# A change to a kernel

A Trainium2 kernel in Tile. Each change is traced through the code before it is run; then its result is given, and at the end why.

## The inputs

From the reference program:

~~~python
kernel_name = 'mk_seq_preln_d1_jaxref_r4_3f6865'
~~~

The reference program's inputs, by name, type and shape:

~~~text
L0_attn_x: float32 [8, 1024, 256]
L0_attn_Wq: float32 [256, 256]
L0_attn_bq: float32 [256]
L0_attn_Wk: float32 [256, 256]
L0_attn_bk: float32 [256]
L0_attn_Wv: float32 [256, 256]
L0_attn_bv: float32 [256]
L0_attn_Wo: float32 [256, 256]
L0_attn_bo: float32 [256]
L0_attn_dp_w1: float32 [256, 128]
L0_attn_dp_b1: float32 [128]
L0_attn_ln_g: float32 [128]
L0_attn_ln_b: float32 [128]
L0_attn_dp_w2: float32 [128, 1]
L0_attn_dp_b2: float32 [1]
L0_attn_g_w1: float32 [1, 16]
L0_attn_g_b1: float32 [16]
L0_attn_g_w2: float32 [16, 1]
L0_attn_g_b2: float32 [1]
L0_ffn_gate_w: float32 [8, 256]
L0_ffn_gate_bias: float32 [8]
L0_ffn_w1: float32 [8, 128, 256]
L0_ffn_w2: float32 [8, 256, 128]
L0_ffn_w3: float32 [8, 128, 256]
L0_ffn_shared_gate_w: float32 [256, 256]
L0_ffn_shared_up_w: float32 [256, 256]
L0_ffn_shared_down_w: float32 [256, 256]
~~~

## The kernel

This version passes the check below. Parts that the changes do not touch are left out, as marked.

~~~python
from collections import deque
from contextlib import ExitStack
import concourse.bass as bass
import concourse.tile as tile
from concourse import mybir
from concourse._compat import with_exitstack
from concourse.masks import make_identity
F32 = mybir.dt.float32
F32R = mybir.dt.float32r
BF16 = mybir.dt.bfloat16
I32 = mybir.dt.int32
AF = mybir.ActivationFunctionType
ALU = mybir.AluOpType
AX = mybir.AxisListType
# ... lines 15 to 21 stand in the diff
NG, HG, HP = 4, 4, 32
NT = S // P
KC = E // P
H1 = 128
GH = 16
NE, FF, SH = 8, 128, 256
# ... lines 28 to 39 stand in the diff
NP3 = 3
# ... lines 41 to 46 stand in the diff
for _n, _k in _VEC:
    VEC[_n] = (NVEC, NVEC + _k)
    NVEC += _k
@with_exitstack
def layer_kernel(ctx: ExitStack, tc: tile.TileContext, x, wqk, bqk, wvh, wo, vec,
                 gate_w, we, out):
    nc = tc.nc
    const = ctx.enter_context(tc.tile_pool(name="const", bufs=1))
    stat = ctx.enter_context(tc.tile_pool(name="stat", bufs=2))
    dram = ctx.enter_context(tc.tile_pool(name="dram", bufs=1, space=DRAM))
    ident = const.tile([P, P], F32, name="ident")
    make_identity(nc, ident)
    nhalf = const.tile([P, NT], F32, name="nhalf")
    nc.gpsimd.memset(nhalf, -0.5)
    before = const.tile([P, NE, NE], F32, name="before")
    nc.gpsimd.memset(before, 1.0)
    nc.gpsimd.affine_select(out=before, in_=before, pattern=[[1, NE], [-1, NE]],
                            compare_op=ALU.is_gt, fill=0.0, base=0, channel_multiplier=0)
    def rows(ap):
        return ap.rearrange("(c p) m -> p c m", p=P)
    def half(ap, m):
        b, hf = divmod(m, 2)
        return ap[b, hf * HB : (hf + 1) * HB, :].rearrange("(t p) e -> p t e", p=P)
    vec_sb = const.tile([P, NVEC], F32, name="vec_sb")
    nc.scalar.dma_start(vec_sb, vec.partition_broadcast(P))
    def par(name):
        a, z = VEC[name]
        return vec_sb[:, a:z]
    def moments(src, n, name, tag, pool):
        st = stat.tile([P, n, 6], F32, name=f"st_{name}", tag="st")
        mv = stat.tile([P, n, 2], F32, name=f"mv_{name}", tag="mv")
        for t in range(n):
            nc.vector.bn_stats(st[:, t, :], src[:, t, :])
        for t in range(n):
            nc.vector.bn_aggr(mv[:, t, :], st[:, t, :])
        ss = pool.tile([P, 2, n], F32, name=f"ss_{name}", tag=tag)
        nc.vector.tensor_scalar(ss[:, 0], mv[:, :, 1], EPS, None, ALU.add)
        nc.gpsimd.tensor_tensor(ss[:, 0], ss[:, 0], nhalf[:, :n], ALU.pow)
        nc.vector.scalar_tensor_tensor(ss[:, 1], mv[:, :, 0], -1.0, ss[:, 0], ALU.mult, ALU.mult)
        return ss
    def normed(dst, src, ss, t):
        nc.scalar.activation(dst, src, AF.Identity, bias=ss[:, 1, t : t + 1], scale=ss[:, 0, t : t + 1])
    def layer_norm(src, dst, n, name):
        ss = moments(src, n, name, "ss", stat)
        for t in range(n):
            normed(dst[:, t, :], src[:, t, :], ss, t)
    def three(ps, w, x, n=KC):
        k = 0
        for c in range(n):
            (wh, wl), (xh, xl) = w(c), x(c)
            for a, v in ((wh, xh), (wh, xl), (wl, xh)):
                nc.tensor.matmul(ps, lhsT=a, rhs=v, start=(k == 0), stop=(k == 3 * n - 1))
                k += 1
    def cut(ps, pool, shape, name, tag):
        hi = pool.tile(shape, F32R, name=f"{name}_h", tag=f"{tag}_h")
        lo = pool.tile(shape, F32R, name=f"{name}_l", tag=f"{tag}_l")
# ... lines 103 to 120 stand in the diff
    nc.gpsimd.memset(maskw, 0.0)
    nc.gpsimd.affine_select(out=maskw, in_=maskw, pattern=[[-1, HB]], compare_op=ALU.is_ge,
                            fill=MASKED, base=HB - P, channel_multiplier=1)
    def split_weights(src, n, m, name):
        raw = exq.tile([P, n, m], F32, name=f"raw_{name}", tag="ex")
        nc.scalar.dma_start(raw, src)
        hi = acon.tile([P, n, m], F32R, name=f"hi_{name}")
        lo = acon.tile([P, n, m], F32R, name=f"lo_{name}")
        nc.scalar.copy(hi, raw)
        nc.gpsimd.tensor_tensor(lo, raw, hi.bitcast(F32), ALU.subtract)
        return hi, lo
    wqk_s = split_weights(rows(wqk), KC, 2 * E, "wqk")
    bqk_sb = acon.tile([P, 4], F32, name="bqk_sb")
    nc.scalar.dma_start(bqk_sb, bqk)
# ... lines 135 to 169 stand in the diff
    for q, k in zip(qst, kst):
        nc.vector.memset(q[KQ:], 0.0)
        nc.gpsimd.memset(k[KQ:], 1.0)
    vs = [acon.tile([P, NT, NH, DH + 1], F32, name=f"v{n}") for n in range(2)]
    for v in vs:
# ... lines 175 to 181 stand in the diff
        dr = stat.tile([P, NT], F32, name=f"dr_{b}", tag="dr")
        for hf in range(2):
            xb = one.tile([P, 4, E], F32, name=f"x_{b}_{hf}", tag="x")
            nc.sync.dma_start(xb, half(x, 2 * b + hf))
            yield
            layer_norm(xb, xb, 4, f"x{b}_{hf}")
            yield
            xh = one.tile([P, KC, HB], F32R, name=f"xh_{b}_{hf}", tag="xh")
            xl = one.tile([P, KC, HB], F32R, name=f"xl_{b}_{hf}", tag="xl")
            for c in range(KC):
                pt = ps_ms.tile([P, HB], F32, name=f"pt_{b}_{hf}_{c}", tag="ms")
                for t in range(4):
                    nc.tensor.transpose(pt[:, t * P : (t + 1) * P], xb[:, t, c * P : (c + 1) * P], ident)
                nc.scalar.copy(xh[:, c, :], pt)
                nc.vector.tensor_tensor(xl[:, c, :], pt, xh[:, c, :].bitcast(F32), ALU.subtract)
                yield
            for j in (2, 0, 3, 1):
                col = slice(j * P, (j + 1) * P)
                pp = ps_ms.tile([P, HB], F32, name=f"pp_{b}_{hf}_{j}", tag="ms")
                three(pp, lambda c: (wqk_s[0][:, c, col], wqk_s[1][:, c, col]),
                      lambda c: (xh[:, c, :], xl[:, c, :]), KC)
                pr = two.tile([P, NP3, HB], BF16, name=f"pr_{b}_{hf}_{j}", tag="pr")
                rest = one.tile([P, HB], F32, name=f"rest_{b}_{hf}_{j}", tag="rest")
                bias = bqk_sb[:, j : j + 1]
                nc.scalar.activation(pr[:, 0, :], pp, AF.Identity, bias=bias)
                nc.vector.scalar_tensor_tensor(rest, pp, bias, pr[:, 0, :], ALU.add, ALU.subtract)
                nc.scalar.copy(pr[:, 1, :], rest)
                nc.gpsimd.tensor_tensor(pr[:, 2, :], rest, pr[:, 1, :], ALU.subtract)
# ... lines 210 to 215 left out
                pv = ps_ms.tile([P, E + H1], F32, name=f"pv_{b}_{n}", tag="ms")
# ... lines 217 to 223 left out
            def wide(name):
# ... lines 225 to 234 left out
        def small(name):
            return par(name).unsqueeze(1).broadcast_to([P, NT, GH])
# ... lines 237 to 243 left out
        nc.scalar.activation(gate, gate, AF.Tanh, bias=par("g_b2"))
# ... lines 245 to 252 left out
    def load(b, g):
        qs, ks = stacks(b, g)
        r = slice((g % 2) * HG * DH, (g % 2 + 1) * HG * DH)
        for dst, part, j in ((ks, KPART, 2 + g // 2), (qs, QPART, g // 2)):
            src = parts_of[b][j][r].rearrange("(i d) k s -> d k i s", d=DH)
            for n, k in enumerate(part):
                nc.scalar.dma_start(dst[n * DH : (n + 1) * DH], src[:, k])
    def maxima(b, g):
# ... lines 261 to 263 left out
        for t in range(NT):
# ... lines 265 to 274 left out
            for i in range(HG):
# ... lines 276 to 280 left out
                if (t % 4, i) == (3, HG - 1):
                    hf = t // 4
                    shift(b, g, hf, mx[:, :, 4 * hf : 4 * hf + 4], m2[:, :, 4 * hf : 4 * hf + 4])
                yield
    def shift(b, g, hf, mx, m2):
        qs, _ = stacks(b, g)
# ... lines 287 to 295 left out
        pt = ps_ms.tile([P, P], BF16, name=f"mt_{b}_{g}_{hf}", tag="ms")
# ... lines 297 to 302 left out
    def exponentials(b, g, qh, t, nxt):
# ... lines 304 to 306 left out
        ex = exq.tile([P, HG, HB], F32, name=f"ex_{b}_{g}_{qh}_{t}", tag="ex")
        for i in range(HG):
            sc = ps_ex.tile([P, HB], F32, name=f"sk_{b}_{g}_{qh}_{t}_{i}", tag="ex")
# ... lines 310 to 313 left out
        if c0 == t * P:
            nc.gpsimd.affine_select(out=ex[:, :, :P], in_=ex[:, :, :P], pattern=[[0, HG], [1, P]],
                                    compare_op=ALU.is_ge, fill=0.0, base=0, channel_multiplier=-1)
# ... lines 317 to 322 left out
    def normalise(b, g, qh):
# ... lines 324 to 326 left out
        if g == 0:
            o_of[b, qh] = one.tile([P, 4, NH, DH], F32, name=f"o_{b}_{qh}", tag=f"o{qh}")
        o = o_of[b, qh]
        pn = ps_ms.tile([P, 4, HG, HP], F32, name=f"pn_{b}_{g}_{qh}", tag="ms")
        for t in range(4):
            nc.tensor.transpose(pn[:, t], avs[:, t * P : (t + 1) * P], ident)
        rec = two.tile([P, 4, HG, 1], F32, name=f"rec_{b}_{g}_{qh}", tag="rec")
        nc.vector.reciprocal(rec, pn[:, :, :, 0:1])
        for t in range(4):
            nc.vector.tensor_tensor(o[:, t, g * HG : (g + 1) * HG, :], pn[:, t, :, 1 : DH + 1],
                                    rec[:, t].broadcast_to([P, HG, DH]), ALU.mult)
        yield
    def project(b):
        ss_of[b] = []
        for hf in range(2):
            xr = one.tile([P, 4, E], F32, name=f"xr_{b}_{hf}", tag="xr")
            nc.sync.dma_start(xr, half(x, 2 * b + hf))
            nc.gpsimd.tensor_tensor(xr, xr, par("bo").unsqueeze(1).broadcast_to([P, 4, E]), ALU.add)
            oT = one.tile([P, KC, HB], F32, name=f"oT_{b}_{hf}", tag="oT")
            o = o_of[b, hf].rearrange("p t h d -> p t (h d)")
            for c in range(KC):
                pt = ps_ms.tile([P, HB], F32, name=f"po_{b}_{hf}_{c}", tag="ms")
                for t in range(4):
                    nc.tensor.transpose(pt[:, t * P : (t + 1) * P], o[:, t, c * P : (c + 1) * P], ident)
                nc.scalar.copy(oT[:, c, :], pt)
            yield
            for t2 in range(2):
                po = ps_ms.tile([P, 2, E], F32, name=f"pw_{b}_{hf}_{t2}", tag="ms")
                for t in range(2):
                    tok = slice((2 * t2 + t) * P, (2 * t2 + t + 1) * P)
                    for c in range(KC):
                        nc.tensor.matmul(po[:, t, :], lhsT=oT[:, c, tok], rhs=wo_sb[:, c, :],
                                         start=(c == 0), stop=(c == KC - 1))
# ... lines 360 to 574 stand in the diff
    class Background:
        def __init__(self):
            self.queue = deque()
            self.pending = 0.0
        def add(self, gen, rate, first=False):
            (self.queue.appendleft if first else self.queue.append)((gen, rate))
        def step(self):
            if not self.queue:
                self.pending = 0.0
                return
            self.pending += self.queue[0][1]
            while self.pending >= 1 and self.queue:
                self.pending -= 1
                self.piece()
        def piece(self):
            try:
                next(self.queue[0][0])
            except StopIteration:
                self.queue.popleft()
# ... lines 594 to 600 stand in the diff
    load(0, 0)
    load(0, 1)
    run(maxima(0, 0))
    for k, (b, g) in enumerate(units):
        if g == 0 and b + 1 < B:
            far.add(prologue(b + 1), PROLOGUE_RATE)
        nxt = maxima(*units[k + 1]) if k + 1 < len(units) else iter(())
        late = deque()
        def weigh_next():
            qh, t, ex = late.popleft()
            weigh(b, g, qh, t, ex)
            if t == ORDER[qh][-1]:
                gen = normalise(b, g, qh)
                next(gen)
                near.add(gen, 1, True)
        for n, (qh, t) in enumerate(STEPS):
            late.append((qh, t, exponentials(b, g, qh, t, nxt)))
            if len(late) > LAG:
# ... lines 619 to 625 stand in the diff
                load(*units[k + 2])
        while late:
            weigh_next()
        run(nxt)
# ... lines 630 to 636 stand in the diff
    from concourse.bass_utils import run_bass_kernel_spmd
    def attn(name):
        return np.asarray(inputs["L0_attn_" + name])
    def ffn(name):
        return np.asarray(inputs["L0_ffn_" + name])
    vec = {k: (ffn(k) if k == "gate_bias" else attn(k)).reshape(-1) for k, _ in _VEC}
    w1, w3 = (np.concatenate([ffn(r), ffn("shared_" + s).reshape(-1, FF, E)]) for r, s in (("w1", "gate_w"), ("w3", "up_w")))
    w2 = np.concatenate([ffn("w2"), ffn("shared_down_w").reshape(E, -1, FF).transpose(1, 0, 2)])
    w13 = np.concatenate([w1.transpose(0, 2, 1), w3.transpose(0, 2, 1)], axis=2)
    arrays = {
        "x": attn("x"),
        "wqk": np.concatenate([attn("Wq"), attn("Wk")], axis=1),
        "bqk": np.concatenate([attn("bq"), attn("bk")]).reshape(4, P).T,
        "wvh": np.concatenate([attn("Wv"), attn("dp_w1")], axis=1),
        "wo": attn("Wo"),
        "vec": np.concatenate([vec[k] for k, _ in _VEC]),
        "gate_w": ffn("gate_w").T,
        "we": np.concatenate([w13.reshape(NX, KC, P, 2 * FF).transpose(0, 2, 1, 3).reshape(NX, P, KC * 2 * FF),
                              w2.transpose(0, 2, 1)], axis=2),
# ... lines 656 to 658 left out
    for name, a in arrays.items():
        a = np.ascontiguousarray(a)
        feed[f"in_{name}"] = a
        args.append(nc.dram_tensor(f"in_{name}", a.shape, mybir.dt.from_np(a.dtype), kind="ExternalInput").ap())
    args.append(nc.dram_tensor("out", (B, S, E), F32, kind="ExternalOutput").ap())
# ... lines 664 to 667 left out
~~~

## The check

Each version is built for the chip and then run in the instruction-level simulator with its race detector on. The run must end, and the outputs must be finite and agree with the reference within bounds. A version can fail by a data race, a semaphore race, a deadlock, NaN or inf, wrong values, a read of memory that it has not written, or a refusal by the build. The simulator fills memory that was never written with NaN and refuses most reads of bytes that still belong to an earlier tile. Tile gives a tile its slot at its first write; tiles of one tag take their slots in the order in which the code first writes them, while other ready work may be reordered; a deadlock over slots is found when the kernel is built.

## Change 1, to the kernel above

~~~diff
--- before.py
+++ after.py
@@ -15,7 +15,6 @@
 PSUM = bass.MemoryType.PSUM
 DRAM = bass.MemoryType.DRAM
 P = 128
-LOG_P = 7
 HB = 512
 B, S, E = 8, 1024, 256
 NH, DH = 16, 16
@@ -28,12 +27,13 @@
 EPS = 1e-5
 DATA = mybir.DependencyInfo(mybir.DependencyClass.Sync, mybir.DependencyReason.DATA)
 NX = NE + SH // FF
-SETTLE = 10
+GROUPS = ((0, 1, 2, 3), (4, 5), (6, 7))
+LOG_BS = 8
+BS = 1 << LOG_BS
+LOADS = 4
 LAG = 2
 PROLOGUE_RATE = 1.0
-FFN_RATE = 2.5
 WE = KC * 2 * FF + E
-NBLK = ((2 * S + NE * (P - 1)) // P + 1) // 2 * 2
 ORDER = ((0, 1, 2, 3), (4, 0, 5, 1, 6, 2, 7, 3))
 MASKED = -1e30
 LOWEST = -3e38
@@ -41,6 +41,8 @@
 QPART = (0, 0, 0, 1, 1, 2)
 KPART = (0, 1, 2, 0, 1, 0)
 KQ = len(QPART) * DH
+def nblk(g):
+    return (2 * S * len(GROUPS[g]) + NE * (BS - 1)) // BS
 _VEC = [("dp_b1", H1), ("ln_g", H1), ("ln_b", H1), ("dp_w2", H1), ("g_w1", GH), ("g_b1", GH),
         ("g_w2", GH), ("bo", E), ("bv", E), ("gate_bias", NE), ("dp_b2", 1), ("g_b2", 1)]
 VEC, NVEC = {}, 0
@@ -103,18 +105,20 @@
         nc.scalar.copy(hi, ps)
         nc.vector.tensor_tensor(lo, ps, hi.bitcast(F32), ALU.subtract)
         return hi, lo
-    acon = ctx.enter_context(tc.tile_pool(name="acon", bufs=1))
-    two = ctx.enter_context(tc.tile_pool(name="two", bufs=2))
-    exq = ctx.enter_context(tc.tile_pool(name="exq", bufs=3))
-    one = ctx.enter_context(tc.tile_pool(name="one", bufs=1))
-    fw = ctx.enter_context(tc.tile_pool(name="fw", bufs=2))
-    fx = ctx.enter_context(tc.tile_pool(name="fx", bufs=1))
-    fwt = ctx.enter_context(tc.tile_pool(name="fwt", bufs=3))
-    adr = ctx.enter_context(tc.tile_pool(name="adr", bufs=2, space=DRAM))
-    ps_ex = ctx.enter_context(tc.tile_pool(name="ps_ex", bufs=2, space=PSUM))
-    ps_mx = ctx.enter_context(tc.tile_pool(name="ps_mx", bufs=3, space=PSUM))
-    ps_av = ctx.enter_context(tc.tile_pool(name="ps_av", bufs=1, space=PSUM))
-    ps_ms = ctx.enter_context(tc.tile_pool(name="ps_ms", bufs=2, space=PSUM))
+    x1s = [dram.tile([NT, P, E], F32, name=f"x1_{b}") for b in range(B)]
+    xn_d = [dram.tile([nblk(g) * BS, E], F32, name=f"xn_d{g}") for g in range(len(GROUPS))]
+    y_d = [dram.tile([nblk(g) * BS, E], F32, name=f"y_d{g}") for g in range(len(GROUPS))]
+    ss_of = {}
+    att = ExitStack()
+    acon = att.enter_context(tc.tile_pool(name="acon", bufs=1))
+    two = att.enter_context(tc.tile_pool(name="two", bufs=2))
+    exq = att.enter_context(tc.tile_pool(name="exq", bufs=3))
+    one = att.enter_context(tc.tile_pool(name="one", bufs=1))
+    adr = att.enter_context(tc.tile_pool(name="adr", bufs=2, space=DRAM))
+    ps_ex = att.enter_context(tc.tile_pool(name="ps_ex", bufs=2, space=PSUM))
+    ps_mx = att.enter_context(tc.tile_pool(name="ps_mx", bufs=3, space=PSUM))
+    ps_av = att.enter_context(tc.tile_pool(name="ps_av", bufs=1, space=PSUM))
+    ps_ms = att.enter_context(tc.tile_pool(name="ps_ms", bufs=2, space=PSUM))
     ident_b = acon.tile([P, P], BF16, name="ident_b")
     make_identity(nc, ident_b)
     maskw = acon.tile([P, HB], BF16, name="maskw")
@@ -135,35 +139,6 @@
     wvh_s = split_weights(rows(wvh), KC, E + H1, "wvh")
     wo_sb = acon.tile([P, KC, E], F32, name="wo_sb")
     nc.scalar.dma_start(wo_sb, rows(wo))
-    gw_s = split_weights(rows(gate_w), KC, NE, "gw")
-    wtab = dram.tile([NX * P, 2, WE], F32, name="wtab")
-    for e in range(NX):
-        raw = exq.tile([P, WE], F32, name=f"raw_e{e}", tag="ex")
-        nc.scalar.dma_start(raw, we[e])
-        nc.gpsimd.tensor_scalar(raw[:, KC * 2 * FF :], raw[:, KC * 2 * FF :], 0.5, None, ALU.mult)
-        wt = fwt.tile([P, 2, WE], F32R, name=f"wt_e{e}", tag="wt")
-        nc.scalar.copy(wt[:, 0], raw)
-        nc.gpsimd.tensor_tensor(wt[:, 1], raw, wt[:, 0].bitcast(F32), ALU.subtract)
-        nc.scalar.dma_start(wtab[e * P : (e + 1) * P], wt.bitcast(F32))
-    earlier = acon.tile([P, P], BF16, name="earlier")
-    nc.gpsimd.memset(earlier, 1.0)
-    nc.gpsimd.affine_select(out=earlier, in_=earlier, pattern=[[1, P]], compare_op=ALU.is_gt, fill=0.0,
-                            base=0, channel_multiplier=-1)
-    ones = acon.tile([P, P], BF16, name="ones")
-    nc.gpsimd.memset(ones, 1.0)
-    starts = acon.tile([1, NBLK], F32, name="starts")
-    for j in range(NBLK):
-        nc.gpsimd.memset(starts[:, j : j + 1], float(j * P))
-    x1s = [dram.tile([NT, P, E], F32, name=f"x1_{b}") for b in range(B)]
-    xn_s = [dram.tile([NT, P, E], F32, name=f"xn_{b}") for b in range(B)]
-    xn_d = [dram.tile([NBLK * P, E], F32, name=f"xn_d{n}") for n in range(2)]
-    y_d = [dram.tile([NBLK * P, E], F32, name=f"y_d{n}") for n in range(2)]
-    zero = exq.tile([P, HG * HB], F32, name="zero", tag="ex")
-    nc.gpsimd.memset(zero, 0.0)
-    for d in xn_d:
-        for j in range(0, NBLK, 8):
-            n = min(8, NBLK - j)
-            nc.scalar.dma_start(d[j * P : (j + n) * P].rearrange("(p j) e -> p (j e)", p=P), zero[:, : n * E])
     NS = 3
     qst = [acon.tile([P, HG, S], BF16, name=f"qst{n}") for n in range(NS)]
     kst = [acon.tile([P, HG, S], BF16, name=f"kst{n}") for n in range(NS)]
@@ -175,7 +150,7 @@
         nc.gpsimd.memset(v[:, :, :, 0:1], 1.0)
     av = ps_av.tile([P, HB], F32, name="av")
     nc.vector.memset(av, 0.0)
-    parts_of, o_of, ss_of = {}, {}, {}
+    parts_of, o_of = {}, {}
     def prologue(b):
         parts_of[b] = [adr.tile([P, NP3, S], BF16, name=f"pd_{b}_{j}", tag=f"pd{j}") for j in range(4)]
         v = vs[b % 2]
@@ -360,215 +335,8 @@
                 nc.vector.tensor_tensor(xr[:, 2 * t2 : 2 * t2 + 2, :], xr[:, 2 * t2 : 2 * t2 + 2, :], po, ALU.add)
                 yield
             nc.sync.dma_start(x1s[b][4 * hf : 4 * hf + 4].rearrange("t p e -> p t e"), xr)
-            ss_of[b].append(moments(xr, 4, f"y{b}_{hf}", f"ssy{hf}", fw))
-            yield
-        ffn.add(shared(b), FFN_RATE)
-    def pair(tag, name):
-        return fw.tile([P, 2, E], F32, name=f"{tag}_{name}", tag=tag)
-    def turned(src, n, name, tag):
-        pt = ps_ms.tile([P, n, P], F32, name=f"pt_{name}", tag="ms")
-        for c in range(n):
-            nc.tensor.transpose(pt[:, c, :], src[:, c * P : (c + 1) * P], ident)
-        return cut(pt, fx if tag == "xt" else fw, [P, n, P], name, tag)
-    def hidden(xts, wts, name):
-        pg = ps_ms.tile([P, 2, 2, FF], F32, name=f"pg_{name}", tag="ms")
-        for k, (xt, wt) in enumerate(zip(xts, wts)):
-            w13 = wt[:, :, : KC * 2 * FF].rearrange("p k (c m) -> p k c m", c=KC)
-            three(pg[:, k], lambda c: (xt[0][:, c], xt[1][:, c]), lambda c: (w13[:, 0, c], w13[:, 1, c]))
-        th = fw.tile([P, 2, FF], F32, name=f"th_{name}", tag="th")
-        nc.scalar.activation(th, pg[:, :, 0], AF.Tanh, scale=0.5)
-        hd = fw.tile([P, 2, FF], F32, name=f"hd_{name}", tag="hd")
-        nc.vector.scalar_tensor_tensor(hd, th, 1.0, pg[:, :, 0], ALU.add, ALU.mult)
-        nc.vector.tensor_tensor(hd, hd, pg[:, :, 1], ALU.mult)
-        yield
-        return turned(hd.rearrange("p k m -> p (k m)"), 2, f"h{name}", "ht")
-    def expert(at, name):
-        wt = fwt.tile([P, 2, WE], F32R, name=f"wt_{name}", tag="wt")
-        nc.sync.dma_start(wt.bitcast(F32), wtab[at])
-        return wt
-    def chunked(xt, k):
-        return tuple(part[:, KC * k : KC * (k + 1)] for part in xt)
-    def two_tiles(ap, n):
-        return ap[n : n + 2].rearrange("t p e -> p t e")
-    def shared(b):
-        sig = fw.tile([P, NT, NE], F32, name=f"sig_{b}", tag="sig")
-        wts = [expert(slice((NE + k) * P, (NE + k + 1) * P), f"s{b}_{k}") for k in range(NX - NE)]
-        for n in range(0, NT, 2):
-            name = f"s{b}_{n}"
-            xr = pair("xr", name)
-            nc.sync.dma_start(xr, two_tiles(x1s[b], n))
-            yield
-            xn = pair("xn", name)
-            for t in range(2):
-                normed(xn[:, t], xr[:, t], ss_of[b][n // 4], n % 4 + t)
-            xt = turned(xn.rearrange("p t e -> p (t e)"), 2 * KC, f"x{name}", "xt")
-            yield
-            nc.sync.dma_start(two_tiles(xn_s[b], n), xn)
-            pl = ps_ms.tile([P, 2, NE], F32, name=f"pl_{name}", tag="ms")
-            for t in range(2):
-                three(pl[:, t], lambda c: (xt[0][:, KC * t + c], xt[1][:, KC * t + c]), lambda c: (gw_s[0][:, c], gw_s[1][:, c]))
-            nc.scalar.activation(sig[:, n : n + 2, :], pl, AF.Exp, scale=-1.0)
-            yield
-            hts = []
-            for t in range(2):
-                hts.append((yield from hidden([chunked(xt, t)] * 2, wts, f"{name}_{t}")))
-                yield
-            py = ps_ms.tile([P, 2, E], F32, name=f"py_{name}", tag="ms")
-            for t in range(2):
-                three(py[:, t], lambda c: (hts[t][0][:, c], hts[t][1][:, c]),
-                      lambda c: (wts[c][:, 0, KC * 2 * FF :], wts[c][:, 1, KC * 2 * FF :]), NX - NE)
-            nc.vector.tensor_tensor(xr, xr, py, ALU.add)
-            yield
-            nc.sync.dma_start(two_tiles(x1s[b], n), xr)
-        yield from routed(b, sig)
-    def top2(val, n, name):
-        full = [P, NT, n, n]
-        other, own = val.unsqueeze(2).broadcast_to(full), val.unsqueeze(3).broadcast_to(full)
-        ahead = one.tile(full, BF16, name=f"ahead_{name}", tag=f"ahead{n}")
-        equal = one.tile(full, BF16, name=f"equal_{name}", tag=f"equal{n}")
-        nc.vector.tensor_tensor(ahead, other, own, ALU.is_gt)
-        nc.vector.tensor_tensor(equal, other, own, ALU.is_equal)
-        nc.vector.tensor_tensor(equal, equal, before[:, :n, :n].unsqueeze(1).broadcast_to(full), ALU.mult)
-        nc.vector.tensor_tensor(ahead, ahead, equal, ALU.add)
-        rank = one.tile([P, NT, n], F32, name=f"rank_{name}", tag=f"rank{n}")
-        nc.vector.tensor_reduce(rank, ahead, AX.X, ALU.add)
-        nc.vector.tensor_scalar(rank, rank, 2.0, None, ALU.is_lt)
-        return rank
-    def running(src, shape, axis, name):
-        sh = 1
-        while sh < shape[axis]:
-            dst = one.tile(shape, F32, name=f"run_{name}_{sh}", tag=f"run{axis}_{sh}")
-            at = lambda a, z: tuple(slice(a, z) if k == axis else slice(None) for k in range(len(shape)))
-            nc.vector.tensor_copy(dst[at(0, sh)], src[at(0, sh)])
-            nc.vector.tensor_tensor(dst[at(sh, None)], src[at(sh, None)], src[at(0, shape[axis] - sh)], ALU.add)
-            src, sh = dst, 2 * sh
-        return src
-    def routed(b, s):
-        sh3 = [P, NT, NE]
-        def small(tag, shape=sh3, dtype=F32):
-            return one.tile(shape, dtype, name=f"{tag}_{b}", tag=f"r_{tag}")
-        nc.vector.tensor_scalar(s, s, 1.0, None, ALU.add)
-        nc.vector.reciprocal(s, s)
-        sc = small("sc")
-        nc.vector.tensor_tensor(sc, s, par("gate_bias").unsqueeze(1).broadcast_to(sh3), ALU.add)
-        duo = sc.rearrange("p t (g k) -> p t g k", k=2)
-        grp = small("grp", [P, NT, NE // 2])
-        nc.vector.tensor_tensor(grp, duo[:, :, :, 0], duo[:, :, :, 1], ALU.add)
-        gsel = top2(grp, NE // 2, f"g{b}")
-        yield
-        nc.vector.tensor_tensor(duo, duo, gsel.unsqueeze(3).broadcast_to([P, NT, NE // 2, 2]), ALU.mult)
-        sel = top2(sc, NE, f"e{b}")
-        yield
-        ew = small("ew")
-        nc.vector.tensor_tensor(ew, s, sel, ALU.mult)
-        den = small("den", [P, NT])
-        nc.vector.tensor_reduce(den, ew, AX.X, ALU.add)
-        nc.vector.tensor_scalar(den, den, 1e-20, None, ALU.add)
-        nc.vector.reciprocal(den, den)
-        nc.vector.tensor_tensor(ew, ew, den.unsqueeze(2).broadcast_to(sh3), ALU.mult)
-        nc.vector.tensor_scalar(ew, ew, 2.5, None, ALU.mult)
-        selb = small("selb", dtype=BF16)
-        nc.vector.tensor_copy(selb, sel)
-        pc = ps_ms.tile([P, 2, NT, NE], F32, name=f"pc_{b}", tag="ms")
-        nc.tensor.matmul(pc[:, 0], lhsT=earlier, rhs=selb, start=True, stop=True)
-        nc.tensor.matmul(pc[:, 1], lhsT=ones, rhs=selb, start=True, stop=True)
-        cnt = small("cnt")
-        nc.vector.tensor_copy(cnt, pc[:, 1])
-        slot = small("slot")
-        nc.vector.tensor_tensor(slot, pc[:, 0], cnt, ALU.subtract)
-        yield
-        total = running(cnt, sh3, 1, f"t{b}")
-        nc.vector.tensor_tensor(slot, slot, total, ALU.add)
-        pad = small("pad", [P, NE])
-        whole = small("whole", [P, NE], I32)
-        nc.vector.tensor_scalar(whole, total[:, NT - 1, :], P - 1.0, None, ALU.add)
-        nc.vector.tensor_scalar(whole, whole, LOG_P, LOG_P, ALU.arith_shift_right, ALU.arith_shift_left)
-        nc.vector.tensor_copy(pad, whole)
-        ends = running(pad, [P, NE], 1, f"e{b}")
-        nc.vector.tensor_tensor(pad, ends, pad, ALU.subtract)
-        nc.vector.tensor_tensor(slot, slot, pad.unsqueeze(1).broadcast_to(sh3), ALU.add)
-        nc.vector.scalar_tensor_tensor(slot, slot, 1.0, sel, ALU.add, ALU.mult)
-        at = small("at", [P, 2, NT])
-        nc.vector.tensor_reduce(at[:, 0], slot, AX.X, ALU.max)
-        nc.vector.tensor_reduce(at[:, 1], slot, AX.X, ALU.add)
-        nc.vector.tensor_tensor(at[:, 1], at[:, 1], at[:, 0], ALU.subtract)
-        yield
-        wt2 = fw.tile([P, 2, NT], F32, name=f"wt2_{b}", tag="wt2")
-        nc.vector.tensor_tensor(slot, slot, at[:, 0].unsqueeze(2).broadcast_to(sh3), ALU.is_equal)
-        nc.vector.tensor_tensor(slot, slot, ew, ALU.mult)
-        nc.vector.tensor_reduce(wt2[:, 0], slot, AX.X, ALU.add)
-        nc.vector.tensor_tensor(ew, ew, slot, ALU.subtract)
-        nc.vector.tensor_reduce(wt2[:, 1], ew, AX.X, ALU.add)
-        ix = fw.tile([P, 2, NT], I32, name=f"ix_{b}", tag="ix")
-        nc.vector.tensor_scalar(ix, at, 1.0, None, ALU.subtract)
-        past = small("past", [1, NBLK, NE])
-        nc.vector.tensor_tensor(past, starts.unsqueeze(2).broadcast_to([1, NBLK, NE]),
-                                ends[0:1].unsqueeze(1).broadcast_to([1, NBLK, NE]), ALU.is_ge)
-        be = small("be", [1, NBLK])
-        nc.vector.tensor_reduce(be, past, AX.X, ALU.add)
-        bi = fw.tile([1, NBLK], I32, name=f"bi_{b}", tag="bi")
-        nc.vector.tensor_scalar(bi, be, NE - 1.0, float(P), ALU.min, ALU.mult)
-        yield
-        xd, yd = xn_d[b % 2], y_d[b % 2]
-        scattered = []
-        for n in range(0, NT, 2):
-            xn = pair("xn", f"t{b}_{n}")
-            nc.sync.dma_start(xn, two_tiles(xn_s[b], n))
-            yield
-            for t in range(2):
-                for k in range(2):
-                    to = bass.IndirectOffsetOnAxis(ap=ix[:, k, n + t : n + t + 1], axis=0)
-                    ins = nc.gpsimd.indirect_dma_start(out=xd, out_offset=to, in_=xn[:, t], in_offset=None).ins
-                    for other in scattered:
-                        tc.declare_no_dep(ins, other, reason="slots differ")
-                    scattered.append(ins)
-                yield
-        for _ in range(SETTLE):
-            yield
-        def fetch(j):
-            wts = []
-            for n in range(j, j + 2):
-                at_row = nc.sync.value_load(bi[0:1, n : n + 1], min_val=0, max_val=(NE - 1) * P)
-                wts.append(expert(bass.ds(at_row, P), f"r{b}_{n}"))
-            xg = pair("xn", f"r{b}_{j}")
-            ins = nc.sync.dma_start(xg, xd[j * P : (j + 2) * P].rearrange("(t p) e -> p t e", p=P)).ins
-            for other in scattered[:-1]:
-                tc.add_manual_dep(ins, other.name, DATA, reason="reads what it scattered")
-            return wts, xg
-        ready = fetch(0)
-        for j in range(0, NBLK, 2):
-            name = f"r{b}_{j}"
-            wts, xg = ready
-            xt = turned(xg.rearrange("p t e -> p (t e)"), 2 * KC, f"x{name}", "xt")
-            yield
-            ht = yield from hidden([chunked(xt, k) for k in range(2)], wts, name)
-            yield
-            py = ps_ms.tile([P, 2, E], F32, name=f"py_{name}", tag="ms")
-            for k, wt in enumerate(wts):
-                three(py[:, k], lambda c: (ht[0][:, k], ht[1][:, k]),
-                      lambda c: (wt[:, 0, KC * 2 * FF :], wt[:, 1, KC * 2 * FF :]), 1)
-            yb = pair("yb", name)
-            nc.scalar.copy(yb, py)
-            if j + 2 < NBLK:
-                ready = fetch(j + 2)
-            yield
-            nc.sync.dma_start(yd[j * P : (j + 2) * P].rearrange("(t p) e -> p t e", p=P), yb)
-        for _ in range(SETTLE):
-            yield
-        for n in range(0, NT, 2):
-            acc = pair("xr", f"a{b}_{n}")
-            nc.sync.dma_start(acc, two_tiles(x1s[b], n))
-            for t in range(2):
-                yg = pair("yb", f"g{b}_{n}_{t}")
-                for k in range(2):
-                    at_slot = bass.IndirectOffsetOnAxis(ap=ix[:, k, n + t : n + t + 1], axis=0)
-                    nc.gpsimd.indirect_dma_start(out=yg[:, k], out_offset=None, in_=yd, in_offset=at_slot)
-                yield
-                for k in range(2):
-                    nc.vector.scalar_tensor_tensor(acc[:, t], yg[:, k], wt2[:, k, n + t : n + t + 1], acc[:, t],
-                                                   ALU.mult, ALU.add)
-            yield
-            nc.sync.dma_start(out[b, n * P : (n + 2) * P, :].rearrange("(t p) e -> p t e", p=P), acc)
+            ss_of[b].append(moments(xr, 4, f"y{b}_{hf}", f"ssy{b}_{hf}", const))
+            yield
     def run(gen):
         for _ in gen:
             pass
@@ -594,7 +362,7 @@
         def finish(self):
             while self.queue:
                 self.piece()
-    near, far, ffn = Background(), Background(), Background()
+    near, far = Background(), Background()
     STEPS = [(qh, t) for qh in range(2) for t in ORDER[qh]]
     units = [(b, g) for b in range(B) for g in range(NG)]
     run(prologue(0))
@@ -619,7 +387,6 @@
                 weigh_next()
             near.step()
             far.step()
-            ffn.step()
             if n == 8 and k + 2 < len(units):
                 if g == 2:
                     far.finish()
@@ -630,7 +397,318 @@
         if g == NG - 1:
             near.add(project(b), 1)
     near.finish()
-    ffn.finish()
+    att.close()
+    ffn_ctx = ctx.enter_context(ExitStack())
+    fcon = ffn_ctx.enter_context(tc.tile_pool(name="fcon", bufs=1))
+    grp = ffn_ctx.enter_context(tc.tile_pool(name="grp", bufs=2))
+    rt = ffn_ctx.enter_context(tc.tile_pool(name="rt", bufs=1))
+    fx = ffn_ctx.enter_context(tc.tile_pool(name="fx", bufs=6))
+    fn = ffn_ctx.enter_context(tc.tile_pool(name="fn", bufs=22))
+    fw = ffn_ctx.enter_context(tc.tile_pool(name="fw", bufs=3))
+    ps_x = ffn_ctx.enter_context(tc.tile_pool(name="ps_x", bufs=2, space=PSUM))
+    ps_g = ffn_ctx.enter_context(tc.tile_pool(name="ps_g", bufs=2, space=PSUM))
+    ps_h = ffn_ctx.enter_context(tc.tile_pool(name="ps_h", bufs=2, space=PSUM))
+    ps_y = ffn_ctx.enter_context(tc.tile_pool(name="ps_y", bufs=2, space=PSUM))
+    earlier = fcon.tile([P, P], BF16, name="earlier")
+    nc.gpsimd.memset(earlier, 1.0)
+    nc.gpsimd.affine_select(out=earlier, in_=earlier, pattern=[[1, P]], compare_op=ALU.is_gt, fill=0.0,
+                            base=0, channel_multiplier=-1)
+    ones = fcon.tile([P, P], BF16, name="ones")
+    nc.gpsimd.memset(ones, 1.0)
+    most = max(nblk(g) for g in range(len(GROUPS)))
+    starts = fcon.tile([1, most], F32, name="starts")
+    for j in range(most):
+        nc.gpsimd.memset(starts[:, j : j + 1], float(j * BS))
+    w_hi = fcon.tile([P, NX * WE], F32R, name="w_hi")
+    w_lo = fcon.tile([P, NX * WE], F32R, name="w_lo")
+    def split(hi, lo, src, shape, name):
+        raw = fw.tile(shape, F32, name=f"raw_{name}", tag="raw")
+        nc.sync.dma_start(raw, src)
+        nc.scalar.copy(hi, raw)
+        nc.vector.tensor_tensor(lo, raw, hi.bitcast(F32), ALU.subtract)
+    gw = [fcon.tile([P, KC, NE], F32R, name=f"gw_{k}") for k in range(2)]
+    split(*gw, rows(gate_w), [P, KC, NE], "gw")
+    for e in (*range(NE, NX), *range(NE)):
+        at = slice(e * WE, (e + 1) * WE)
+        split(w_hi[:, at], w_lo[:, at], we[e], [P, WE], f"e{e}")
+    w_s = [w[:, NE * WE :].rearrange("p (k w) -> p k w", k=NX - NE) for w in (w_hi, w_lo)]
+    def pair(tag, name, pool=fw):
+        return pool.tile([P, 2, E], F32, name=f"{tag}_{name}", tag=tag)
+    def two_tiles(ap, n):
+        return ap[n : n + 2].rearrange("t p e -> p t e")
+    def turned(pool, src, n, name, tag):
+        pt = pool.tile([P, n, P], F32, name=f"pt_{name}", tag=tag)
+        for c in range(n):
+            nc.tensor.transpose(pt[:, c, :], src[:, c * P : (c + 1) * P], ident)
+        return cut(pt, fw, [P, n, P], name, tag)
+    def turn_x(xn, name):
+        return turned(ps_x, xn.rearrange("p t e -> p (t e)"), 2 * KC, f"x{name}", "xt")
+    def silu(pg, name):
+        th = fw.tile([P, 2, FF], F32, name=f"th_{name}", tag="th")
+        nc.scalar.activation(th, pg[:, :, 0], AF.Tanh, scale=0.5)
+        hd = fw.tile([P, 2, FF], F32, name=f"hd_{name}", tag="hd")
+        nc.vector.scalar_tensor_tensor(hd, th, 1.0, pg[:, :, 0], ALU.add, ALU.mult)
+        nc.vector.tensor_tensor(hd, hd, pg[:, :, 1], ALU.mult)
+        return hd
+    def turn_h(hd, name):
+        return turned(ps_h, hd.rearrange("p k m -> p (k m)"), 2, f"h{name}", "ht")
+    def at(parts, *ix):
+        return tuple(p[(slice(None), *ix)] for p in parts)
+    class Shared:
+        def __init__(self, g, b, n, xn, sig):
+            self.b, self.n, self.name, self.xn, self.sig = b, n, f"s{b}_{n}", xn, sig
+            self.xr = pair("xr", self.name)
+            nc.sync.dma_start(self.xr, two_tiles(x1s[b], n))
+        def first(self):
+            for t in range(2):
+                normed(self.xn[:, t], self.xr[:, t], ss_of[self.b][self.n // 4], self.n % 4 + t)
+            self.xt = turn_x(self.xn, self.name)
+        def second(self):
+            pl = ps_y.tile([P, 2, NE], F32, name=f"pl_{self.name}", tag="y")
+            for t in range(2):
+                three(pl[:, t], lambda c: at(self.xt, KC * t + c), lambda c: at(gw, c))
+            nc.scalar.activation(self.sig, pl, AF.Exp, scale=-1.0)
+            self.hd = []
+            for t in range(2):
+                name = f"{self.name}_{t}"
+                pg = ps_g.tile([P, 2, 2, FF], F32, name=f"pg_{name}", tag="g")
+                three(pg, lambda c: at(self.xt, KC * t + c),
+                      lambda c: at(w_s, slice(None), slice(c * 2 * FF, (c + 1) * 2 * FF)))
+                self.hd.append(silu(pg, name))
+        def third(self):
+            self.ht = [turn_h(hd, f"{self.name}_{t}") for t, hd in enumerate(self.hd)]
+        def fourth(self):
+            py = ps_y.tile([P, 2, E], F32, name=f"py_{self.name}", tag="y")
+            for t in range(2):
+                three(py[:, t], lambda c: at(self.ht[t], c), lambda c: at(w_s, c, slice(KC * 2 * FF, None)), NX - NE)
+            nc.vector.tensor_tensor(self.xr, self.xr, py, ALU.add)
+            nc.sync.dma_start(two_tiles(x1s[self.b], self.n), self.xr)
+    class Block:
+        def __init__(self, g, j, scattered, expert):
+            self.g, self.name, self.expert = g, f"r{g}_{j}", expert
+            self.span = slice(j * BS, (j + 1) * BS)
+            self.xg = pair("xg", self.name)
+            ins = nc.sync.dma_start(self.xg, self.slots(xn_d[g])).ins
+            for other in scattered[:-1]:
+                tc.add_manual_dep(ins, other.name, DATA, reason="reads what it scattered")
+        def slots(self, ap):
+            return ap[self.span].rearrange("(t p) e -> p t e", p=P)
+        def weights(self, a, n):
+            col = bass.ds(self.expert() + a, n)
+            return w_hi[:, col], w_lo[:, col]
+        def first(self):
+            self.xt = turn_x(self.xg, self.name)
+        def second(self):
+            pg = ps_g.tile([P, 2, 2, FF], F32, name=f"pg_{self.name}", tag="g")
+            for t in range(2):
+                three(pg[:, t], lambda c: at(self.xt, KC * t + c), lambda c: self.weights(c * 2 * FF, 2 * FF))
+            self.hd = silu(pg, self.name)
+        def third(self):
+            self.ht = turn_h(self.hd, self.name)
+        def fourth(self):
+            py = ps_y.tile([P, 2, E], F32, name=f"py_{self.name}", tag="y")
+            for t in range(2):
+                three(py[:, t], lambda c: at(self.ht, t), lambda c: self.weights(KC * 2 * FF, E), 1)
+            yb = pair("yb", self.name)
+            nc.scalar.copy(yb, py)
+            nc.sync.dma_start(self.slots(y_d[self.g]), yb)
+    def top2(val, nt, n, name):
+        full = [P, nt, n, n]
+        other, own = val.unsqueeze(2).broadcast_to(full), val.unsqueeze(3).broadcast_to(full)
+        ahead = rt.tile(full, BF16, name=f"ahead_{name}", tag="ahead")
+        equal = rt.tile(full, BF16, name=f"equal_{name}", tag="equal")
+        nc.vector.tensor_tensor(ahead, other, own, ALU.is_gt)
+        yield
+        nc.vector.tensor_tensor(equal, other, own, ALU.is_equal)
+        yield
+        nc.vector.tensor_tensor(equal, equal, before[:, :n, :n].unsqueeze(1).broadcast_to(full), ALU.mult)
+        yield
+        nc.vector.tensor_tensor(ahead, ahead, equal, ALU.add)
+        yield
+        rank = rt.tile([P, nt, n], F32, name=f"rank_{name}", tag=f"rank{n}")
+        nc.vector.tensor_reduce(rank, ahead, AX.X, ALU.add)
+        nc.vector.tensor_scalar(rank, rank, 2.0, None, ALU.is_lt)
+        yield
+        return rank
+    def running(src, shape, axis, name):
+        sh = 1
+        while sh < shape[axis]:
+            dst = rt.tile(shape, F32, name=f"run_{name}_{sh}", tag=f"run{axis}{len(shape)}_{sh}")
+            part = lambda a, z: tuple(slice(a, z) if k == axis else slice(None) for k in range(len(shape)))
+            nc.vector.tensor_copy(dst[part(0, sh)], src[part(0, sh)])
+            nc.vector.tensor_tensor(dst[part(sh, None)], src[part(sh, None)], src[part(0, shape[axis] - sh)], ALU.add)
+            src, sh = dst, 2 * sh
+        return src
+    class Routing:
+        def __init__(self, g):
+            self.g, self.nt, self.nb = g, NT * len(GROUPS[g]), nblk(g)
+            self.sig = grp.tile([P, self.nt, NE], F32, name=f"sig_{g}", tag="sig")
+            self.xn, self.scattered, self.loaded, self.chosen = {}, [], {}, False
+        def choose(self):
+            g, nt, s = self.g, self.nt, self.sig
+            sh3 = [P, nt, NE]
+            def small(tag, shape=sh3, dtype=F32, pool=rt):
+                return pool.tile(shape, dtype, name=f"{tag}_{g}", tag=f"r_{tag}")
+            nc.vector.tensor_scalar(s, s, 1.0, None, ALU.add)
+            nc.vector.reciprocal(s, s)
+            yield
+            sc = small("sc")
+            nc.vector.tensor_tensor(sc, s, par("gate_bias").unsqueeze(1).broadcast_to(sh3), ALU.add)
+            duo = sc.rearrange("p t (g k) -> p t g k", k=2)
+            two_of = small("two", [P, nt, NE // 2])
+            nc.vector.tensor_tensor(two_of, duo[:, :, :, 0], duo[:, :, :, 1], ALU.add)
+            gsel = yield from top2(two_of, nt, NE // 2, f"g{g}")
+            nc.vector.tensor_tensor(duo, duo, gsel.unsqueeze(3).broadcast_to([P, nt, NE // 2, 2]), ALU.mult)
+            sel = yield from top2(sc, nt, NE, f"e{g}")
+            selb = small("selb", dtype=BF16)
+            nc.vector.tensor_copy(selb, sel)
+            pc = [ps_h.tile(sh3, F32, name=f"pc_{g}_{k}", tag="ht") for k in range(2)]
+            for p, w in zip(pc, (earlier, ones)):
+                nc.tensor.matmul(p, lhsT=w, rhs=selb, start=True, stop=True)
+            cnt, slot = small("cnt"), small("slot")
+            nc.vector.tensor_copy(cnt, pc[1])
+            nc.vector.tensor_tensor(slot, pc[0], cnt, ALU.subtract)
+            yield
+            total = running(cnt, sh3, 1, f"t{g}")
+            yield
+            nc.vector.tensor_tensor(slot, slot, total, ALU.add)
+            pad, whole = small("pad", [P, NE]), small("whole", [P, NE], I32)
+            nc.vector.tensor_scalar(whole, total[:, nt - 1, :], BS - 1.0, None, ALU.add)
+            nc.vector.tensor_scalar(whole, whole, LOG_BS, LOG_BS, ALU.arith_shift_right, ALU.arith_shift_left)
+            nc.vector.tensor_copy(pad, whole)
+            ends = running(pad, [P, NE], 1, f"e{g}")
+            nc.vector.tensor_tensor(pad, ends, pad, ALU.subtract)
+            nc.vector.tensor_tensor(slot, slot, pad.unsqueeze(1).broadcast_to(sh3), ALU.add)
+            nc.vector.scalar_tensor_tensor(slot, slot, 1.0, sel, ALU.add, ALU.mult)
+            both = small("both", [P, 2, nt])
+            nc.vector.tensor_reduce(both[:, 0], slot, AX.X, ALU.max)
+            nc.vector.tensor_reduce(both[:, 1], slot, AX.X, ALU.add)
+            nc.vector.tensor_tensor(both[:, 1], both[:, 1], both[:, 0], ALU.subtract)
+            self.ix = small("ix", [P, 2, nt], I32, grp)
+            nc.vector.tensor_scalar(self.ix, both, 1.0, None, ALU.subtract)
+            yield
+            for i in range(nt):
+                b, n = GROUPS[g][i // NT], i % NT
+                for k in range(2):
+                    ins = nc.gpsimd.indirect_dma_start(out=xn_d[g], out_offset=self.index(k, i),
+                                                       in_=self.xn[b, n // 2][:, n % 2], in_offset=None).ins
+                    for other in self.scattered:
+                        tc.declare_no_dep(ins, other, reason="slots differ")
+                    self.scattered.append(ins)
+            past = small("past", [1, self.nb, NE])
+            wide = [1, self.nb, NE]
+            nc.vector.tensor_tensor(past, starts[:, : self.nb].unsqueeze(2).broadcast_to(wide),
+                                    ends[0:1].unsqueeze(1).broadcast_to(wide), ALU.is_ge)
+            be = small("be", [1, self.nb])
+            nc.vector.tensor_reduce(be, past, AX.X, ALU.add)
+            self.bi = small("bi", [1, most], I32, grp)
+            nc.vector.tensor_scalar(self.bi[:, : self.nb], be, NE - 1.0, float(WE), ALU.min, ALU.mult)
+            yield
+            ew, den = small("ew"), small("den", [P, nt])
+            nc.vector.tensor_tensor(ew, s, sel, ALU.mult)
+            nc.vector.tensor_reduce(den, ew, AX.X, ALU.add)
+            nc.vector.tensor_scalar(den, den, 1e-20, None, ALU.add)
+            nc.vector.reciprocal(den, den)
+            yield
+            nc.vector.tensor_tensor(ew, ew, den.unsqueeze(2).broadcast_to(sh3), ALU.mult)
+            nc.vector.tensor_scalar(ew, ew, 2.5, None, ALU.mult)
+            self.wt2 = small("wt2", [P, 2, nt], pool=grp)
+            nc.vector.tensor_tensor(slot, slot, both[:, 0].unsqueeze(2).broadcast_to(sh3), ALU.is_equal)
+            nc.vector.tensor_tensor(slot, slot, ew, ALU.mult)
+            nc.vector.tensor_reduce(self.wt2[:, 0], slot, AX.X, ALU.add)
+            nc.vector.tensor_tensor(ew, ew, slot, ALU.subtract)
+            nc.vector.tensor_reduce(self.wt2[:, 1], ew, AX.X, ALU.add)
+            self.chosen = True
+            yield
+        def index(self, k, i):
+            return bass.IndirectOffsetOnAxis(ap=self.ix[:, k, i : i + 1], axis=0)
+        def expert(self, j):
+            if j not in self.loaded:
+                n = min(LOADS, self.nb - j)
+                _, vals = nc.values_load_multi_w_load_instructions(
+                    self.bi[0:1, j : j + n], engines=(mybir.EngineType.PE,), min_val=0, max_val=(NE - 1) * WE,
+                    bass_reorder=False)
+                self.loaded.update(zip(range(j, j + n), vals))
+            return self.loaded[j]
+        def combine(self):
+            g, held = self.g, deque()
+            def add():
+                i, acc, ygs = held.popleft()
+                b, n = GROUPS[g][i // NT], i % NT
+                for t, yg in enumerate(ygs):
+                    for k in range(2):
+                        nc.vector.scalar_tensor_tensor(acc[:, t], yg[:, k], self.wt2[:, k, i + t : i + t + 1], acc[:, t],
+                                                       ALU.mult, ALU.add)
+                nc.sync.dma_start(out[b, n * P : (n + 2) * P, :].rearrange("(t p) e -> p t e", p=P), acc)
+            for i in range(0, self.nt, 2):
+                acc = pair("acc", f"a{g}_{i}")
+                nc.sync.dma_start(acc, two_tiles(x1s[GROUPS[g][i // NT]], i % NT))
+                ygs = []
+                for t in range(2):
+                    yg = pair("yg", f"g{g}_{i}_{t}", fx)
+                    for k in range(2):
+                        nc.gpsimd.indirect_dma_start(out=yg[:, k], out_offset=None, in_=y_d[g],
+                                                     in_offset=self.index(k, i + t))
+                    ygs.append(yg)
+                    yield
+                held.append((i, acc, ygs))
+                if len(held) > 1:
+                    add()
+                    yield
+            while held:
+                add()
+                yield
+    back = deque()
+    pipe = deque()
+    FETCH = 2
+    def behind():
+        while back:
+            try:
+                next(back[0])
+                return
+            except StopIteration:
+                back.popleft()
+    def advance():
+        for item in list(pipe):
+            if item[1]:
+                item[1].popleft()()
+        while pipe and not pipe[0][1]:
+            pipe.popleft()
+    def push(item):
+        pipe.append((item, deque((item.first, item.second, item.third, item.fourth))))
+        advance()
+    routings = [Routing(g) for g in range(len(GROUPS))]
+    def shared_items(g):
+        r = routings[g]
+        for i in range(0, r.nt, 2):
+            b, n = GROUPS[g][i // NT], i % NT
+            xn = r.xn[b, n // 2] = pair("xn", f"n{b}_{n}", fn)
+            yield Shared(g, b, n, xn, r.sig[:, i : i + 2, :])
+    def block_items(g):
+        r = routings[g]
+        for j in range(r.nb):
+            yield Block(g, j, r.scattered, lambda j=j: r.expert(j))
+    def flush():
+        while pipe:
+            advance()
+            behind()
+    for g in range(len(GROUPS)):
+        for item in shared_items(g):
+            push(item)
+            for _ in range(4):
+                behind()
+        advance()
+        back.append(routings[g].choose())
+    for g in range(len(GROUPS)):
+        while not routings[g].chosen:
+            behind()
+        for item in block_items(g):
+            push(item)
+            behind()
+        flush()
+        back.append(routings[g].combine())
+    while back:
+        behind()
 def kernel(**inputs):
     import numpy as np
     import concourse.bacc as bacc
~~~

### Trace

1. The diff, in its order.
 - Constants: `LOG_P`, `SETTLE`, `FFN_RATE`, `NBLK` go. `GROUPS`, `LOG_BS = 8`, `BS = 256`, `LOADS`, `nblk(g)` come.
 - Pools: attention pools move under `att`. `fw`, `fx`, `fwt` leave that phase. `x1s`, `xn_d`, `y_d` are made early, one `xn_d`/`y_d` per group.
 - Weight preparation: `gw_s`, `wtab`, the 0.5 `tensor_scalar`, `earlier`, `ones`, `starts`, `xn_s` and the `zero` fill of `xn_d` go.
 - `project`: `ss_of` moves to `const`, tags `ssy{b}_{hf}`. The old FFN generators go.
 - After `near.finish()`: `att.close()`, new SBUF pools, four PSUM pools, resident `w_hi`/`w_lo`, and classes `Shared`, `Block`, `Routing` with a pipeline.

2. PSUM. `pt` for xt is 4*128*4 = 2048 bytes, `pg` 2*2*128*4 = 2048, `py` 2*256*4 = 2048, `pc` 32*8*4 = 1024. Four pools of two banks give 8 banks. The attention pools hold 2+3+1+2 = 8 and are closed first. This fits.

3. SBUF in the FFN phase, bytes per partition.
 - `fcon`: 2*10*768*4 = 61440, gw 128, earlier and ones 512, starts 160: 62240.
 - `fn`: 22*2048 = 45056. `fx`: 6*2048 = 12288.
 - `fw`: 3*(3072 + 4096 + 2048 + 2048 + 8192) = 58368.
 - `grp`: 2*(1024 + 256 + 160 + 256) = 3392.
 - `rt`: about 21920.
 - `const`: ident 512, nhalf 32, before 256, vec_sb 1082*4 = 4328, ssy 16*32 = 512: 5640.
 The sum is 208904, plus 384 for the printed `stat` tags: 209288 against about 208 KiB. It fits on printed lines; some `stat` tiles may stand in lines left out.

4. Statistics. `moments(..., f"ssy{b}_{hf}", const)` makes 16 tags with one buffer each, so all survive until `normed` reads `ss_of[b][n // 4]`. With n = 6 that is index 1 and column 2 + t. Correct.

5. Does `xr` with three buffers deadlock? Item 3's load is coded before item 0's `fourth`, so the fourth slot waits for item 0's store. That store needs item 0's `ht` and `py`, neither of which waits for item 3. Other ready work may pass the blocked load, so it resolves.

6. `xn` has 22 buffers. Group 0 uses 16, and group 1's first six fill the rest. The 23rd waits for group 0's scatters. `choose` reaches them in roughly 15 to 20 pieces, and each push runs `behind()` four times, so they are coded by about the fifth push. This closes.

7. `grp` has two buffers and three groups. `ix_2` takes the slot of `ix_0`, which `combine(0)` reads later in the code. `combine(0)` needs `y_d[0]`, `x1s`, `wt2_0` and its own `acc`/`yg` tiles. Group 0's blocks need `bi_0` and `xn_d[0]`. The `pc_2` tiles in tag `ht` are read before `ix_2` is written, so they do not hold group 0's `ht`. No cycle through `choose(2)` is found; `bi_2` and `wt2_2` behave alike.

8. Block count. `nblk(0) = (8192 + 2040)//256 = 39`, and `nblk(1) = nblk(2) = (4096 + 2040)//256 = 23`. The padded total is a multiple of 256 not above 10232, hence at most 39*256 = 9984. Scatter indices stay inside.

9. Ordering in `xn_d`. Scatters are declared independent, as slots differ. A block's load gets `for other in scattered[:-1]: tc.add_manual_dep(...)`, plus the tracked dependency on the last one. `while not routings[g].chosen` ensures the list is complete. No race here.

10. Who writes the padding rows? Group 0 scatters 32 tiles * 2 * 128 = 8192 rows. `block_items` runs j = 0..38 and `self.slots(xn_d[g])` loads 256 rows each, 9984 in all. So 1792 rows are read that no scatter wrote. Group 1 scatters 4096 of 5888 rows. Formerly `zero` was stored over every row of `xn_d`; that loop is removed. The only remaining writer of `xn_d` is `indirect_dma_start(out=xn_d[g], ...)`.

11. Does something screen those rows? `Block.first` passes `self.xg` straight to `turn_x`. Even the last block, j = 38, is computed whatever the counts, with the expert clamped by `ALU.min` to 7. Never-written bytes are NaN in the simulator. In a partly filled block, if the transpose is evaluated as `in.T @ identity`, NaN*0 also spoils real tokens' columns. If it only moves data, NaN stays in padding rows, yet still turns up on the way. The 1792-row gap in group 0 exists for every input.

12. Scale of the second weight. `hd = (tanh(g/2)+1)*g*up` is twice silu(g)*up. The earlier code cancelled this with `tensor_scalar(raw[:, KC * 2 * FF :], ..., 0.5, ...)`. The new `split` copies `raw` unscaled, and the host's `w2` line has no 0.5. The routed factor is 2.5 in both versions. So shared and routed outputs are doubled: a second fault, seen only at the final comparison.

13. Expert registers: `min(LOADS, nb - j)` loads four, the last group j = 36 three. The column is expert*768 + a, at most 5376 + 768 = 6144, inside 7680. In bounds.

14. Weighing: step 10 is certain and is met while blocks run, before outputs are compared; step 12 is certain but later. The uninitialised rows are DRAM filled with NaN, read by a legal DMA, so the failure is expected to appear as non-finite values on the way. A report as an unwritten read is the near alternative.

Verdict before the run: it produces NaN or inf (chance of passing: 2 in 100).

### Result

The version produced NaN or inf.

~~~text
NonfiniteError: xn_d0_83 has 27136 nan elements, 41.40625%
~~~

## Trying a fix

Step 10 names it: `xn_d0_83` is group 0's `xn_d`, and 27136 NaNs at 41.40625% are 106 unscattered rows of one 256-row block load. Every group's buffer needs its zero fill again. Step 12's missing 0.5 is a separate fault, mended in `silu`.

~~~diff
--- before.py
+++ after.py
@@ -140,4 +140,11 @@
     wo_sb = acon.tile([P, KC, E], F32, name="wo_sb")
     nc.scalar.dma_start(wo_sb, rows(wo))
+    zero = exq.tile([P, HG * HB], F32, name="zero", tag="ex")
+    nc.gpsimd.memset(zero, 0.0)
+    for g, d in enumerate(xn_d):
+        tiles = nblk(g) * BS // P
+        for j in range(0, tiles, 8):
+            n = min(8, tiles - j)
+            nc.scalar.dma_start(d[j * P : (j + n) * P].rearrange("(p j) e -> p (j e)", p=P), zero[:, : n * E])
     NS = 3
     qst = [acon.tile([P, HG, S], BF16, name=f"qst{n}") for n in range(NS)]
@@ -449,5 +456,5 @@
         hd = fw.tile([P, 2, FF], F32, name=f"hd_{name}", tag="hd")
         nc.vector.scalar_tensor_tensor(hd, th, 1.0, pg[:, :, 0], ALU.add, ALU.mult)
-        nc.vector.tensor_tensor(hd, hd, pg[:, :, 1], ALU.mult)
+        nc.vector.scalar_tensor_tensor(hd, hd, 0.5, pg[:, :, 1], ALU.mult, ALU.mult)
         return hd
     def turn_h(hd, name):
~~~

The fill covers 78, 46 and 46 row tiles in 22 stores before any scatter, so padding rows carry zeros through every block. `zero` needs 8192 bytes, the size of `ex`, so no space is added. The 0.5 in `silu` is an exact scaling and serves shared and routed experts alike. What remains is a hidden ordering or slot fault in the new pipeline, since the first run ended at the first NaN; that seems less likely than a pass. Chance of passing: 85 in 100.

The patched version passed the check.

The pass confirms that zeroed padding removes the non-finite read, and that the new pipeline completes with correct values; the patched version was not run on a chip. The patch cures the fault and keeps the redesign. It costs 22 early stores and one turn of an `ex` slot, which waits for them. The 0.5 in `silu` is required by the arithmetic, but no run tested either hunk alone.

## Why change 1 failed

The rule comes from the check: memory never written holds NaN in the simulator, and a read of it can end the run before any arithmetic uses the data. Here the message names `xn_d0`, and its percentage gives 65536 elements, the size of one block's load, so it is that DMA's read that was refused. Before the change, the `zero` memset and its DMA loop over `xn_d` protected the same whole-block loads.

Harm on a chip is unclear. `combine` gathers only scattered slots, so padding results are discarded. Padding rows do share a TensorE transpose with real tokens, which the Trainium skill's TensorE page describes as `out = in.T @ identity`; how leftover NaN bits would behave there was not run.

The trace in hindsight. The trace's verdict was right, and steps 10 and 12 hold. Step 11 left the transpose's handling of NaN conditional. The message names `xn_d0` itself, so that question is not settled.

The failing run stopped before step 12's missing 0.5 could show. The patched version restores the factor in `silu`, on the hidden activations instead of on `w2`, and no run shows the doubled outputs by themselves.

Step 3's total was explicitly short of possible `stat` tiles in left-out lines, but the build got as far as a run, so space held. That also settles the slot-deadlock doubts of steps 5, 6 and 7 for the failing version, and the pass does so for the patched version.

To carry over. When a buffer filled by scatter is read in whole padded blocks, compare rows read with rows scattered, and check that any fill of the padding survives a rewrite, along with scale factors folded into the removed preparation.
